# A change to a kernel

A Trainium2 kernel in raw Bass. Each change is traced through the code before it is run; then its result is given, and at the end why.

## The inputs

From the reference program:

~~~python
kernel_name = 'mk_gnn_ffn_d2_gnn_r8_2bf898'
~~~

The reference program's inputs, by name, type and shape:

~~~text
x: float32 [6250, 256]
src: int32 [106250]
dst: int32 [106250]
edge_attr_3: float32 [106250, 3]
L0_gnn_W: float32 [256, 256]
L0_gnn_a_src: float32 [8, 32]
L0_gnn_a_dst: float32 [8, 32]
L0_gnn_edge_W: float32 [256, 3]
L0_gnn_edge_b: float32 [256]
L0_gnn_bias: float32 [256]
L0_ffn_W_fx: float32 [256, 512]
L0_ffn_b_fx: float32 [512]
L0_ffn_W_x: float32 [256, 512]
L0_ffn_b_x: float32 [512]
L0_ffn_W_slice: float32 [64, 64]
L0_ffn_b_slice: float32 [64]
L0_ffn_W_q: float32 [64, 64]
L0_ffn_W_k: float32 [64, 64]
L0_ffn_W_v: float32 [64, 64]
L0_ffn_W_out: float32 [512, 256]
L0_ffn_b_out: float32 [256]
L0_ffn_temperature: float32 [1, 8, 1, 1]
L1_gnn_W_u: float32 [8, 256]
L1_gnn_b_u: float32 [8]
L1_gnn_W_v: float32 [8, 256]
L1_ffn_Wr: float32 [256, 8]
L1_ffn_br: float32 [8]
L1_ffn_ln_g: float32 [8, 256]
L1_ffn_ln_b: float32 [8, 256]
L1_ffn_W1: float32 [8, 256, 1024]
L1_ffn_b1: float32 [8, 1024]
L1_ffn_W2: float32 [8, 1024, 256]
L1_ffn_b2: float32 [8, 256]
~~~

## The kernel

This version passes the check below. Parts that the changes do not touch are left out, as marked.

~~~python
import numpy as np
import concourse.bass as bass
from concourse import mybir
from contextlib import ExitStack
F32 = mybir.dt.float32
BF16 = mybir.dt.bfloat16
I32 = mybir.dt.int32
ALU = mybir.AluOpType
ACT = mybir.ActivationFunctionType
AX = mybir.AxisListType.X
N = 6250
E = 106250
D = 256
H = 8
HD = D // H
P = 125
NT = N // P
EP = E // P
Q = 128
QT = -(-N // Q)
NPAD = QT * Q
QL = N - (QT - 1) * Q
C = 4
# ... lines 24 to 32 left out
LN_EPS = 1e-5
G = 64
FH = 8
X = 8
# ... lines 37 to 44 left out
    def link(self, ins, wait=True):
        ins.then_inc(self.sem, 1)
        self.n += 1
        if wait:
            self.wait()
# ... lines 50 to 57 left out
def over(ap, axis, n):
    a = ap.unsqueeze(axis)
    shape = list(a.shape)
    shape[axis] = n
    return a.broadcast_to(shape)
def peeled(eng, n, body):
    body(0, True)
    with eng.Fori(1, n) as u:
        body(u, False)
# ... lines 67 to 74 left out
    def sb(self, name, shape, dt=F32):
        return self.stack.enter_context(self.nc.sbuf_tensor(name, shape, dt))
    def ps(self, name, shape, dt=F32):
        return self.stack.enter_context(self.nc.psum_tensor(name, shape, dt))
# ... lines 79 to 85 left out
        self.a, self.b, self.rstd, self.nbias = (m.sb(name + s, [p, nt]) for s in ("_na", "_nb", "_rstd", "_nbias"))
    def tile(self, v, t, x):
        return v.bn_stats(self.st[:, bass.ds(t, 1), :].rearrange("p a c -> p (a c)"), x.rearrange("p a c -> p (a c)"))
    def statistics(self, eng, v, x):
        n = self.unroll
        with eng.Fori(0, self.nt // n) as u:
            for r in range(n):
                self.tile(v, n * u + r, x[:, bass.ds(n * u + r, 1), :])
    def variance(self, v, ch, done, ts=slice(None)):
        st = self.st[:, ts, :]
        a, b, rstd, nbias = (ap[:, ts] for ap in (self.a, self.b, self.rstd, self.nbias))
# ... lines 97 to 103 left out
    def scales(self, v, ch, done, ts=slice(None)):
        rstd, nbias = self.rstd[:, ts], self.nbias[:, ts]
        ch.link(v.reciprocal(rstd, rstd))
        v.tensor_tensor(nbias, nbias, rstd, ALU.mult).then_inc(done, 1)
def sort_nodes(nc, K, ins, dr):
    with ExitStack() as stack:
        m = Mem(nc, stack)
        J, R, RB, W, GT, PG, B = 2, 10, 5, 10, 10, 5, 2
# ... lines 112 to 116 left out
        norm = Norm(m, "p")
# ... lines 118 to 128 left out
        ones = m.sb("p_ones", [P, 1], BF16)
# ... lines 130 to 169 left out
        pT = [m.ps(f"o_pT{r}", [128, 2, 256]) for r in range(2)]
# ... lines 171 to 174 left out
        pW = pM[:, 64:128].rearrange("p (k c) -> p k c", k=2)
# ... lines 176 to 179 left out
        rstd, nbias = norm.rstd, norm.nbias
# ... lines 181 to 190 left out
        row_ok = m.sem("o_row_ok"); row_out = [m.sem(f"o_row_out{j}") for j in range(RB)]
# ... lines 192 to 371 left out
                ch.link(v.tensor_scalar(diag[:], K["ident"][0:QT, 0:QT], dmax[:], float(C), ALU.mult, ALU.mult))
# ... lines 373 to 377 left out
                v.tensor_copy(K["end"][:], pC[:, 0, QT:QT + 1])
                v.tensor_scalar(K["sb"][:], pC[:, 2, 0:QT], -3.0, None, ALU.add)
# ... lines 380 to 401 left out
                def normed(u, r):
                    tc = bass.ds(W * u + r, 1)
                    s.activation(xn[:, r % 2, :], x[:, tc, :].rearrange("p a c -> p (a c)"), ACT.Identity,
                                 bias=nbias[:, tc], scale=rstd[:, tc]).then_inc(xn_ok, 1)
                def turned(u, r):
                    act.wait_ge(t_ok, W * u + (r + 1))
                    s.activation(xnT[:, r % 2, :, :], pT[r % 2][:, :, 0:P], ACT.Copy).then_inc(xnT_ok, 1)
# ... lines 409 to 414 left out
                def group(u, first, last_group):
                    for r in range(W):
                        if r < W - 1 or not last_group:
                            normed(u, r + 1)
                        turned(u, r)
                        if r > 0:
                            rows(u, r - 1, first and r - 1 < RB)
                    rows(u, W - 1, False)
# ... lines 423 to 439 left out
                def turn(t, b):
                    pe.wait_ge(xn_ok, t + 1)
                    for k in range(2):
                        last = t_.transpose(pT[b][:, k, 0:P], xn[:, b, k * 128:(k + 1) * 128], K["ident"][0:P, 0:P])
                    last.then_inc(t_ok, 1)
                def product(t, b, early):
                    pe.wait_ge(xnT_ok, t + 1)
                    if not early:
                        pe.sem_inc(pace, 1)
                        pe.wait_ge(row_ok, t - 1)
                    for k in range(2):
                        last = t_.matmul(pH[b][:, 0:D + 2 * H], xnT[:, b, k, :], wx[:, k, :], start=(k == 0), stop=(k == 1))
                    last.then_inc(h_ok, 1)
                def group(u, first, last_group):
                    for r in range(W):
                        if r < W - 1 or not last_group:
                            turn(W * u + (r + 1), (r + 1) % 2)
                        product(W * u + r, r % 2, first and r < 2)
# ... lines 458 to 492 left out
def windows(nc, K, ins, dr, m, dall):
    T = lambda n: m.sem("x_" + n)
# ... lines 495 to 512 left out
    flat = lambda ap: ap.rearrange("p e c -> p (e c)")
# ... lines 514 to 516 left out
    xk = K["x"]
# ... lines 518 to 523 left out
    pW = [m.ps(f"x_pW{k}", [128, 512]) for k in range(2)]
    pB = m.ps("x_pB", [Q, 512])
    w_in = T("w_in"); bxb_ok = T("bxb_ok"); w_ok = T("w_ok"); wch = T("wch")
    g3 = lambda ap: ap.rearrange("p (h g) -> p h g", h=FH)
    def store(eng, who, mine):
# ... lines 529 to 536 left out
        def ends(g):
# ... lines 538 to 554 left out
    with nc.Block() as block:
# ... lines 556 to 631 left out
        def _(act):
# ... lines 633 to 637 left out
            act.dma_start(K["gb"][:], ins["L0_gnn_bias"].unsqueeze(0).broadcast_to([Q, D])).then_inc(w_in, 16)
# ... lines 639 to 641 left out
        def _(sp):
            at = lambda ap: sp.value_load(ap, min_val=0, max_val=CMAX - WIN)
            to = at(K["end"][:])
            sp.wait_ge(tail_ok, 1)
            sp.dma_start(to_slots(to), flat(tailw[:])).then_inc(tail_out, 16)
# ... lines 647 to 649 left out
            with sp.Fori(0, count(sp)) as f:
                sp.wait_ge(more_ok, f + 1)
                sp.sem_inc(pace, 1)
                to = at(mdest[:])
                sp.dma_start(to_slots(to), flat(more[:])).then_inc(more_out, 16)
                sp.wait_ge(more_out, 16 * f + 16)
                sp.sem_inc(stored, 1)
def graph(nc, K, ins, dr, layer):
    first_layer = layer == 0
    vscale = layer == 1
    rows_d, xk = dr[f"rows{layer}"], K["x"]
    L = f"g{layer}_"
    MW = D + H
    with ExitStack() as stack:
# ... lines 664 to 668 left out
        R = 4
        recs = m.sb(L + "recs", [Q, R, REC])
        rows = m.sb(L + "rows", [Q, R, C, RW])
        msg = m.sb(L + "msg", [Q, 2, C, MW])
# ... lines 673 to 675 left out
        accs = m.sb(L + "accs", [Q, MW])
# ... lines 677 to 679 left out
        pA = m.ps(L + "pA", [Q, 2, 512])
        pp = m.ps(L + "pp", [Q, 512])
        if first_layer:
            LW = HD + 2
            ew = m.sb(L + "ew", [128, C, D])
            prod = m.sb(L + "prod", [Q, 2, C * H, LW])
            recT = m.sb(L + "recT", [128, 2, Q])
            pE = m.ps(L + "pE", [Q, 2, C * D])
# ... lines 688 to 700 stand in the diff
        def bounds(eng, t):
            return (eng.value_load(K["ct"][0:1, bass.ds(t, 1)], min_val=0, max_val=CMAX - 2 * WIN),
                    eng.value_load(K["lt"][0:1, bass.ds(t, 1)], min_val=2, max_val=CMAX - WIN))
        def by_tile(eng, body, end):
            def tile(t, lo, last):
                body(t, lo, True, False, False)
                with eng.Fori(lo + 1, last) as i:
                    body(t, i, False, False, False)
                body(t, last, False, True, isinstance(t, int) and t == QT - 1)
                return last
            tile(0, 0, bounds(eng, 0)[1])
            with eng.Fori(1, QT - 1) as t:
                tile(t, *bounds(eng, t))
            end(tile(QT - 1, *bounds(eng, QT - 1)))
        with nc.Block() as block:
            @block.sync
            def _(sp):
                n2 = groups(sp, K)
                if first_layer:
                    sp.wait_ge(w_zero, 2)
                    for j in range(C):
                        sp.dma_start(ew[4 * j + 1:4 * j + 4, j, :], ins["L0_gnn_edge_WT"]).then_inc(w_in, 16)
                        sp.dma_start(ew[REC:REC + 1, j, :], ins["L0_gnn_edge_b"].unsqueeze(0)).then_inc(w_in, 16)
                def load(u, r):
                    sp.dma_start(recs[:, r, :], dr["slots"][:, bass.ds(4 * u + r, 1), :].rearrange("q a c -> q (a c)").bitcast(F32)).then_inc(rec_in[r], 16)
                def relay(u, r):
                    sp.wait_ge(rows_in[r], 16 * C * (u + 1))
# ... lines 728 to 733 stand in the diff
                        if first_layer:
                            sp.wait_ge(recT_ps, 4 * u + (r + 1))
                            sp.sem_inc(pace, 1)
                        load(u + 1, r)
                if first_layer:
                    for r in range(R):
                        sp.wait_ge(rec_in[r], 16 * (n2 + 3))
# ... lines 741 to 745 left out
            def _(pool):
                n2 = groups(pool, K)
                def gather(u, first):
                    for r in range(R):
                        pool.wait_ge(rec_in[r], 16 * u + 16)
                        pool.sem_inc(pace, 1)
                        if not first:
                            pool.wait_ge(msg_ok, 4 * (u - 1) + (r + 1))
# ... lines 754 to 762 left out
            def _(pe):
                t_ = nc.tensor
                n2 = groups(pe, K)
                def transpose(u, r):
                    first = isinstance(u, int) and u == 0 and r == 0
                    u, r = u + r // R, r % R
                    pe.wait_ge(rec_in[r], 16 * u + 16)
                    if not first:
                        pe.sem_inc(pace, 1)
                        pe.wait_ge(recT_ok, 4 * u + r)
                    t_.transpose(pRT[:, 0:Q], recs[:, r, :], K["ident"][:]).then_inc(recT_ps, 1)
                def encode(i, b, early):
                    pe.wait_ge(recT_ok, i + 1)
                    if not early:
                        pe.sem_inc(pace, 1)
                        pe.wait_ge(enc_free, i - 1)
                    for c in range(0, C * D, 512):
                        last = t_.matmul(pE[:, b, c:c + 512], recT[:, b, :], ew[:].rearrange("p c d -> p (c d)")[:, c:c + 512], start=True, stop=True)
                    last.then_inc(enc_ok, 1)
                def aggregate(i, b):
                    pe.wait_ge(msg_ok, i + 1)
                    pe.sem_inc(pace, 1)
                    for j in range(C):
                        t_.matmul(pA[:, b, 0:MW], K["ident"][:], msg[:, b, j, :], start=(j == 0), stop=False)
                    pe.wait_ge(acc_ok, i + 1)
                    t_.matmul(pA[:, b, 0:MW], K["ident"][:], accs[:], start=False, stop=True).then_inc(agg_ok, 1)
# ... lines 789 to 799 stand in the diff
                    pe.wait_ge(w_in, 32 * C)
                    transpose(0, 0)
                    transpose(0, 1)
# ... lines 803 to 810 stand in the diff
                def record(i, b):
                    act.wait_ge(recT_ps, i + 1)
                    act.sem_inc(pace, 1)
                    s.activation(row_of(recT[0:REC, b, :]) if not isinstance(b, int) else recT[0:REC, b, :], pRT[:, 0:Q], ACT.Copy).then_inc(recT_ok, 1)
                def lanes(t, i):
                    act.wait_ge(rows_ok, i + 1)
                    act.sem_inc(pace, 1)
# ... lines 818 to 823 stand in the diff
                        lanes(t + 1 if closes else t, i + 1)
                    act.wait_ge(dd_ok, i + 1)
                    act.sem_inc(pace, 1)
                    if vscale and not (isinstance(i, int) and i == 0):
                        act.wait_ge(agg_ok, i)
                        act.sem_inc(pace, 1)
                    d_ = row_of(dd[:, b2, :])
                    s.activation(by_chunk_head(msg[:, b2, :, :])[:, :, :, HD], d_[:, 0:C * H].rearrange("p (c h) -> p c h", h=H), ACT.Exp)
                    if vscale and opens:
                        s.activation(row_of(cs[:, b2, :]), d_[:, 0:H], ACT.Copy, scale=0.0)
                    elif vscale:
                        s.activation(row_of(cs[:, b2, :]), d_[:, C * H:], ACT.Exp)
                    s.activation(pp[:, 0:C * H], d_[:, 0:C * H], ACT.Exp).then_inc(pp_ok, 1)
# ... lines 837 to 842 stand in the diff
                    of, to = row_of(pA[:, bass.ds((i + 1) % 2, 1), 0:MW]), accs[:]
                    if opens:
                        s.activation(accf[:], of, ACT.Copy).then_inc(cs_ok, 1)
                        s.activation(to, of, ACT.Copy, scale=0.0).then_inc(acc_ok, 1)
                    else:
# ... lines 848 to 850 left out
                        of, to = by_head(of), by_head(to)
                        for h in range(H):
                            last = s.activation(to[:, h, :], of[:, h, :], ACT.Copy, scale=cs[:, 0, h:h + 1])
                        last.then_inc(acc_ok, 1)
                if first_layer:
                    act.wait_ge(w_zero, 3)
                    record(0, 0)
# ... lines 858 to 864 stand in the diff
                NL = 3
                v.memset(al[:], 0.0).then_inc(w_zero, 1)
                if first_layer:
                    v.memset(recT[:], 1.0)
                    v.memset(ew[:], 0.0).then_inc(w_zero, 1)
                v.memset(accs[:], 0.0).then_inc(w_zero, 1 if first_layer else 2)
                dve.wait_ge(w_zero, 3)
                heads = lambda ap: ap.rearrange("p (c h) -> p c h", h=H)
                def products(t, i):
                    dve.wait_ge(enc_ok, i + 1)
                    dve.sem_inc(pace, 1)
                    b2 = bass.ds(i % 2, 1)
                    to = prod[:, b2, :, 0:HD].rearrange("p a (c h) w -> p (a c) h w", h=H)
                    v.scalar_tensor_tensor(to, row_of(pE[:, b2, :]).rearrange("p (c h w) -> p c h w", c=C, h=H), 0.0,
                                           over(by_head(row_of(dall[:, bass.ds(t, 1), 0:D])), 1, C), ALU.max, ALU.mult).then_inc(enc_free, 1)
                def messages(i):
                    b2, b4 = bass.ds(i % 2, 1), bass.ds(i % R, 1)
                    dve.wait_ge(pp_ok, i + 1)
                    dve.sem_inc(pace, 1)
                    if first_layer:
                        to, of, by = by_chunk_head(msg[:, b2, :, :])[:, :, :, 0:HD], by_chunk_head(rows[:, b4, :, 0:D]), over(heads(pp[:, 0:C * H]), 3, HD)
                    else:
                        chans = lambda ap: ap.rearrange("p a c (w h) -> p (a c) w h", h=H)
                        to, of, by = chans(msg[:, b2, :, 0:D]), chans(rows[:, b4, :, 0:D]), over(heads(pp[:, 0:C * H]), 2, HD)
                    v.tensor_tensor(to, of, by, ALU.mult).then_inc(msg_ok, 1)
                def rescale(i):
                    dve.wait_ge(agg_ok, i + 1)
                    dve.sem_inc(pace, 1)
# ... lines 893 to 899 stand in the diff
                        to = row_of(xk[:, bass.ds(t, 1), :])
                        fc.link(v.tensor_tensor(by_head(to), by_head(got)[:, :, 0:HD], over(den[:], 2, HD), ALU.mult))
                        fc.link(v.tensor_tensor(to, to, row_of(dall[:, bass.ds(t, 1), RW:RX]), ALU.add))
# ... lines 903 to 911 stand in the diff
                    ch = Chain(dve, cch, i * NL)
                    alb = row_of(al[:, b2, :])
                    mnb = row_of(al[:, o2, C * H:])
                    sc = alb[:, 0:C * H]
                    if first_layer:
# ... lines 917 to 920 left out
                        ch.link(v.reduce_sum(sc, prod[:, b2, :, :].rearrange("p a g w -> p (a g) w"), axis=AX), wait=False)
                    else:
                        dve.wait_ge(rows_ok, i + 1)
                        dve.sem_inc(pace, 1)
                        ch.link(v.tensor_tensor(heads(sc), rows[:, bass.ds(i % R, 1), :, D:D + H].rearrange("p a c w -> p (a c) w"),
                                                over(row_of(sdst[:, bass.ds(t, 1), :]), 1, C), ALU.add), wait=False)
# ... lines 927 to 930 left out
                    v.tensor_tensor(heads(row_of(dd[:, b2, :])[:, 0:n * H]), heads(alb[:, 0:n * H]), over(mnb, 1, n), ALU.subtract).then_inc(dd_ok, 1)
# ... lines 932 to 941 left out
                    if vscale and opens and not start:
                        dve.wait_ge(agg_ok, i + 1)
                        dve.sem_inc(pace, 1)
                        finish(t - 1, row_of(pA[:, o2, 0:MW]))
                def end(i):
                    if vscale:
                        rescale(i)
                    dve.wait_ge(agg_ok, i + 2)
                    dve.sem_inc(pace, 1)
                    finish(QT - 1, row_of(pA[:, bass.ds(i % 2, 1), 0:MW]))
# ... lines 952 to 954 left out
def paired(eng, n, body):
    body(0, True, False)
    with eng.Fori(1, n - 1) as u:
        body(u, False, False)
    body(n - 1, False, True)
def slice_ffn(nc, K, ins, dr):
    with ExitStack() as stack:
        m = Mem(nc, stack)
        INNER = FH * G
        NU = QT // 2
        x1 = K["x"]
        swT = m.sb("f_swT", [128, 4, QT, Q])
        norm = K["norm0"]
# ... lines 968 to 970 left out
        w_in = m.sem("f_w_in")
# ... lines 972 to 975 left out
        flat = lambda ap: ap.rearrange("p a c -> p (a c)")
        with ExitStack() as s2:
            m2 = Mem(nc, s2)
            T = lambda n: m2.sem("f0_" + n)
# ... lines 980 to 1002 left out
        with ExitStack() as s2:
            m2 = Mem(nc, s2)
            T = lambda n: m2.sem("f1_" + n)
            XB, W = 6, 6
            xn = m2.sb("f1_xn", [Q, XB, D + 1])
            xnT = m2.sb("f1_xnT", [128, 2, 2, Q])
            lg = m2.sb("f1_lg", [Q, 2, INNER])
# ... lines 1010 to 1012 left out
            pT = m2.ps("f1_pT", [128, 2, 128])
# ... lines 1014 to 1019 left out
            with nc.Block() as block:
                @block.tensor
                def _(pe):
                    t_ = nc.tensor
                    def turn(u, r):
                        pe.wait_ge(xn_ok, W * u + (r + 1))
                        if not (isinstance(u, int) and u == 0 and r == 0):
                            pe.sem_inc(pace, 1)
                            pe.wait_ge(xnT_ok, W * u + r)
                        for k in range(2):
                            last = t_.transpose(pT[:, k, 0:Q], xn[:, r % XB, k * 128:(k + 1) * 128], K["ident"][0:Q, 0:Q])
                        last.then_inc(t_ok, 1)
                    def logits(u, r, early):
                        pe.wait_ge(xnT_ok, W * u + (r + 1))
                        if not early:
                            pe.sem_inc(pace, 1)
                            pe.wait_ge(sub_ok, W * u + (r - 1))
                        for k in range(2):
                            last = t_.matmul(pL[r % 2][:], xnT[:, r % 2, k, :], wc[:, k, :], start=(k == 0), stop=(k == 1))
                        last.then_inc(lg_ok, 1)
                    def group(u, first, last_group):
                        for r in range(W + 1 if last_group else W):
# ... lines 1042 to 1046 left out
                            ends = last_group and r == W
# ... lines 1048 to 1063 left out
                def _(act):
                    s = nc.scalar
                    def normed(u, r, early):
                        tc = bass.ds(W * u + r, 1)
                        if not early:
                            act.wait_ge(s_ok, W * u + (r - XB + 1))
                            act.sem_inc(pace, 1)
                        s.activation(xn[:, r % XB, 0:D], flat(x1[:, tc, :]), ACT.Identity, bias=norm.nbias[:, tc],
                                     scale=norm.rstd[:, tc]).then_inc(xn_ok, 1)
                    def turned(u, r):
                        act.wait_ge(t_ok, W * u + (r + 1))
                        s.activation(xnT[:, r % 2, :, :], pT[:, :, 0:Q], ACT.Copy).then_inc(xnT_ok, 1)
                    def keep(u, r):
                        t = W * u + r
                        act.wait_ge(s_ok, t + 1)
                        act.sem_inc(pace, 1)
                        s.activation(swT[:, :, bass.ds(t, 1), :].rearrange("p k a c -> p (k a) c"), pS[:, :, 0:Q], ACT.Copy).then_inc(swT_ok, 1)
# ... lines 1081 to 1128 left out
                    def group(u, first, last_group):
                        for r in range(W + 1 if last_group else W):
                            if r + 1 <= W or not last_group:
                                front(u, r + 1, first and r + 1 < 2)
                            back(u, r, first and r < 2)
# ... lines 1134 to 1245 left out
        with ExitStack() as s2:
            m2 = Mem(nc, s2)
            T = lambda n: m2.sem("f3_" + n)
# ... lines 1249 to 1251 left out
            RB, PB, GT, LAG = 8, 4, 7, 10
            row = m2.sb("f3_row", [Q, RB, RW])
            pY = [m2.ps(f"f3_pY{b}", [Q, 512]) for b in range(PB)]
            pT = [m2.ps(f"f3_pT{b}", [128, 2, 256]) for b in range(2)]
            pU = [m2.ps(f"f3_pU{b}", [Q, 512]) for b in range(2)]
            w_in = T("w_in"); init = T("init"); y_ok = T("y_ok"); y_used = T("y_used"); vch = T("vch")
            tile_ok = T("tile_ok"); stats = T("stats"); sq = T("sq"); rst = T("rst"); xn_ok = T("xn_ok"); t_ok = T("t_ok"); xnT_ok = T("xnT_ok"); u_ok = T("u_ok")
            row_ok = T("row_ok"); row_out = [T(f"row_out{j}") for j in range(RB)]
            ng, last_slot = QT // GT, QT + LAG + 2
            with nc.Block() as block:
# ... lines 1262 to 1278 left out
                def _(pe):
                    t_ = nc.tensor
                    def product(t):
                        if t >= PB:
                            pe.wait_ge(y_used, t - PB + 1)
                        for k in range(4):
                            last = t_.matmul(pY[t % PB][:, 0:D], swT[:, k, t, :], mm[:, k, :], start=(k == 0), stop=(k == 3))
                        last.then_inc(y_ok, 1)
                    def turn(t):
                        pe.wait_ge(xn_ok, t + 1)
                        if t >= 2:
                            pe.wait_ge(xnT_ok, t - 1)
                        for k in range(2):
                            last = t_.transpose(pT[t % 2][:, k, 0:Q], row[:, t % RB, k * 128:(k + 1) * 128], K["ident"][:])
                        last.then_inc(t_ok, 1)
# ... lines 1294 to 1310 left out
                def _(act):
# ... lines 1312 to 1316 left out
                    def normed(t):
                        act.wait_ge(rst, t // GT + 1)
                        if t >= RB:
                            act.wait_ge(row_out[t % RB], 16 * (t // RB))
                        s.activation(row[:, t % RB, 0:D], x1[:, t, :], ACT.Identity, bias=norm.nbias[:, t:t + 1],
                                     scale=norm.rstd[:, t:t + 1]).then_inc(xn_ok, 1)
                    def turned(t):
                        act.wait_ge(t_ok, t + 1)
                        if t >= 2:
                            act.wait_ge(u_ok, t - 1)
                        s.activation(xnT[:, t % 2, :, :], pT[t % 2][:, :, 0:Q], ACT.Copy).then_inc(xnT_ok, 1)
# ... lines 1328 to 1336 left out
                def _(dve):
                    v = nc.vector
                    ch = Chain(dve, vch)
                    def update(t):
# ... lines 1341 to 1343 left out
                        norm.tile(v, t, x1[:, t:t + 1, :]).then_inc(tile_ok, 1)
                    def ready(t):
                        dve.wait_ge(u_ok, t + 1)
                        v.tensor_copy(K["sdst"][:, t, :], pU[t % 2][:, H:2 * H])
                        v.tensor_tensor(row[:, t % RB, D:RW], pU[t % 2][:, 0:2 * H], bu[:], ALU.add).then_inc(row_ok, 1)
                    for p in range(last_slot):
# ... lines 1350 to 1358 left out
                        if p == LAG:
                            dve.wait_ge(w_in, 48)
                        if 0 <= p - LAG - 1 < QT:
                            ready(p - LAG - 1)
def experts(nc, K, ins, dr, out):
    with ExitStack() as stack:
        m = Mem(nc, stack)
        NU = QT // 2
        flat = lambda ap: ap.rearrange("p a c -> p (a c)")
# ... lines 1368 to 1376 left out
        with ExitStack() as s2:
            m2 = Mem(nc, s2)
# ... lines 1379 to 1391 stand in the diff
            hot = [m2.sb(f"e0_hot{k}", [Q, QT, X]) for k in range(2)]
            both = m2.sb("e0_both", [Q, QT, X])
# ... lines 1394 to 1396 left out
            tot = lg[:].rearrange("p t e -> p (t e)").rearrange("p (e t) -> p e t", e=X)
# ... lines 1398 to 1402 left out
            ends = m2.sb("e0_ends", [Q, X])
# ... lines 1404 to 1418 left out
            at_lo = m2.sb("e0_at_lo", [Q, B, Q])
            at_hi = m2.sb("e0_at_hi", [Q, B, MT])
# ... lines 1421 to 1439 stand in the diff
                    for to, nm in ((gl, "L1_ffn_ln_g"), (bl, "L1_ffn_ln_b"), (b1, "L1_ffn_b1")):
                        sp.dma_start(to[:], ins[nm].rearrange("e (k p) -> p e k", p=128), allow_slow_non_contiguous=True).then_inc(w2_in, 16)
# ... lines 1442 to 1444 left out
                    kept = dr["tok"][1:1 + NPAD, :].rearrange("(t q) c -> q t c", q=Q)
                    for g in range(QT // GT):
                        sp.wait_ge(row_ok, GT * (g + 1))
                        sp.dma_start(kept[:, g * GT:(g + 1) * GT, :], xall[:, g * GT:(g + 1) * GT, :]).then_inc(tok_out, 16)
                    sp.wait_ge(tok_out, 16 * (QT // GT + 1))
                    sp.wait_ge(w2_in, 16 * (X + 3))
# ... lines 1451 to 1477 stand in the diff
                    t_.matmul(pR[:, 0:F], K["tri"][:], full, start=True, stop=True)
                    t_.matmul(pR[:, F:F + X], K["tri"][0:QL, :], both[0:QL, QT - 1, :], start=True, stop=True)
                    t_.matmul(pC[:, 0:F], K["ones"][:], full, start=True, stop=True)
                    t_.matmul(pC[:, F:F + X], K["ones"][0:QL, :], both[0:QL, QT - 1, :], start=True, stop=True).then_inc(r_ok, 1)
# ... lines 1482 to 1487 left out
                @block.scalar
                def _(act):
# ... lines 1490 to 1544 stand in the diff
                        ch.link(v.reduce_max(best[k][:], src[:], axis=AX))
                        ch.link(v.tensor_tensor(tmp[:], src[:], over(best[k][:], 2, X), ALU.is_lt))
                        ch.link(v.scalar_tensor_tensor(tmp[:], tmp[:], float(X), over(iota_e[:], 1, QT), ALU.mult, ALU.add))
                        ch.link(v.tensor_reduce(pick[:], tmp[:], AX, ALU.min))
                        ch.link(v.tensor_tensor(hot[k][:], over(iota_e[:], 1, QT), over(pick[:], 2, X), ALU.is_equal))
                        if k == 0:
# ... lines 1551 to 1559 stand in the diff
                    v.tensor_copy(xall[:, :, D], K["pt"][:, :, 0])
                    v.tensor_copy(xall[:, :, D + 1], wgt0[:])
                    v.memset(xall[:, :, D + 3], 0.0)
                    v.tensor_tensor(xall[:, :, D + 2], best[1][:], wgt0[:], ALU.mult).then_inc(meta_ok, 1)
# ... lines 1564 to 1587 left out
                    for t in range(QT):
                        for k in range(2):
# ... lines 1590 to 1593 left out
                            v.tensor_scalar(at_hi[:, s % B, :], iota_q[:, 0:MT], hi[k][:, t:t + 1], code[k][:, t:t + 1], ALU.is_equal, ALU.mult).then_inc(at_ok, 1)
# ... lines 1595 to 1623 left out
        with ExitStack() as s2:
            m2 = Mem(nc, s2)
            T = lambda n: m2.sem("e1_" + n)
            b2 = K["x"][:, 0:X, :]
# ... lines 1628 to 1653 left out
            with nc.Block() as block:
# ... lines 1655 to 1706 left out
                def _(pe):
# ... lines 1708 to 1717 left out
                    def hidden(u, b):
                        t = 2 * u + b
                        early = isinstance(t, int) and t < 2
# ... lines 1721 to 1742 left out
                    def group(u, first, last_group):
                        for b in range(2):
                            t = 2 * u + b
                            if b == 0 or not last_group:
                                hidden(u + b, 1 - b)
                            if not last_group:
                                rows_turn(u + 1, b)
                            outputs(t, b, expert(pe, t))
# ... lines 1751 to 1755 left out
                def _(act):
# ... lines 1757 to 1778 left out
                    def group(u, first, last_group):
                        for b in range(2):
                            t = 2 * u + b
                            if not last_group:
                                affine(t + 2, b)
                            if b == 0 or not last_group:
                                units(t + 1, 1 - b)
# ... lines 1786 to 1790 left out
                def _(dve):
                    v = nc.vector
                    dve.wait_ge(b_in, 16)
                    def keep(u, b):
# ... lines 1795 to 1806 left out
                    def group(u, first, last_group):
                        for b in range(2):
# ... lines 1809 to 1814 left out
                            v.tensor_tensor(ys[:, b, :], pY[b][:], flat(b2[:, bass.ds(e, 1), :]), ALU.add).then_inc(sch, 1)
# ... lines 1816 to 1818 left out
                            v.tensor_scalar(ys[:, b, :], ys[:, b, :], wgt[:, b:b + 1], None, ALU.mult).then_inc(ys_ok, 1)
# ... lines 1820 to 1828 left out
def layouts(inputs):
    T = np.ascontiguousarray
# ... lines 1831 to 1837 left out
def program(nc, ins, out):
    with ExitStack() as stack:
        m = Mem(nc, stack)
        K = {"ident": m.sb("k_ident", [128, 128]), "tri": m.sb("k_tri", [128, 128]), "ones": m.sb("k_ones", [128, 128]),
             "iota64": m.sb("k_iota64", [128, NB]), "pt": m.sb("k_pt", [Q, QT, 4], I32), "rp": m.sb("k_rp", [Q, QT]),
             "deg": m.sb("k_deg", [Q, QT]), "ct": m.sb("k_ct", [1, QT + 2], I32),
             "lt": m.sb("k_lt", [1, QT], I32), "wt": m.sb("k_wt", [1, QT + 2], I32), "cap": m.sb("k_cap", [Q, QT]), "end": m.sb("k_end", [1, 1], I32), "sb": m.sb("k_sb", [1, QT], I32), "dc": m.sb("k_dc", [1, QT], I32)}
# ... lines 1845 to 1852 left out
        K["sdst"] = m.sb("k_sdst", [Q, QT, H])
        with ExitStack() as s2:
            m2 = Mem(nc, s2)
            K["gb"] = m2.sb("k_gb", [Q, D])
            K["wc"] = m2.sb("k_wc", [128, 2, FH * G])
            K["bc"] = m2.sb("k_bc", [Q, FH * G])
# ... lines 1859 to 1864 stand in the diff
        "L0_ffn_W_fx", "L0_ffn_b_fx", "L0_ffn_b_x", "L0_ffn_W_slice", "L0_ffn_b_slice", "L0_ffn_W_q", "L0_ffn_W_k",
        "L0_ffn_W_v", "L0_ffn_W_out", "L0_ffn_b_out", "L0_ffn_temperature", "L1_gnn_b_u", "L1_ffn_Wr", "L1_ffn_br",
# ... lines 1867 to 1881 left out
~~~

## The check

Each version is built for the chip and then run in the instruction-level simulator with its race detector on. The run must end, and the outputs must be finite and agree with the reference within bounds. A version can fail by a data race, a semaphore race, a deadlock, NaN or inf, wrong values, a read of memory that it has not written, or a refusal by the build. The simulator fills memory that was never written with NaN and refuses most reads of bytes that still belong to an earlier tile.

## Change 1, to the kernel above

~~~diff
--- before.py
+++ after.py
@@ -688,13 +688,17 @@
             pRT = m.ps(L + "pRT", [REC, 512])
             gb, norm = K["gb"], K["norm0"]
         else:
-            sdst = K["sdst"]
+            sdst, norm, wr, raw = K["sdst"], K["norm1"], K["wr"], K["raw"]
             fin = m.sb(L + "fin", [Q, D])
+            turned = m.sb(L + "turned", [128, 2, Q])
+            pT = m.ps(L + "pT", [128, 2, 256])
+            pG = m.ps(L + "pG", [Q, 512])
         S = lambda n: m.sem(L + n)
         rec_in = [S(f"rec_in{r}") for r in range(R)]; rows_in = [S(f"rows_in{r}") for r in range(R)]
         rows_ok = S("rows_ok"); w_in = S("w_in"); w_zero = S("w_zero"); pace = S("pace"); cch = S("cch"); fch = S("fch")
         recT_ps = S("recT_ps"); recT_ok = S("recT_ok"); enc_ok = S("enc_ok"); enc_free = S("enc_free"); lane_ok = S("lane_ok")
         dd_ok = S("dd_ok"); pp_ok = S("pp_ok"); cs_ok = S("cs_ok"); msg_ok = S("msg_ok"); acc_ok = S("acc_ok"); agg_ok = S("agg_ok"); x_ok = S("x_ok")
+        wr_in = S("wr_in"); turn_ok = S("turn_ok"); turned_ok = S("turned_ok"); routed = S("routed"); kept = S("kept"); moved = S("moved")
         row_of = lambda ap: ap.rearrange("p a h -> p (a h)")
         by_head = lambda ap: ap.rearrange("p (h w) -> p h w" if first_layer else "p (w h) -> p h w", h=H)
         by_chunk_head = lambda ap: ap.rearrange("p a c (h w) -> p (a c) h w" if first_layer else "p a c (w h) -> p (a c) h w", h=H)
@@ -728,6 +732,8 @@
                     sp.sem_inc(rows_ok, 1)
                 for r in range(R):
                     load(0, r)
+                if not first_layer:
+                    sp.dma_start(wr[:], ins["L1_ffn_Wr"].rearrange("(k p) e -> p k e", p=128)).then_inc(wr_in, 16)
                 with sp.Fori(0, n2 + (2 if first_layer else 1)) as u:
                     for r in range(R):
                         relay(u, r)
@@ -789,11 +795,44 @@
                 def group(u, first):
                     for r in range(R):
                         i = 4 * u + r
-                        if first_layer:
-                            encode(i + 2, r % 2, False)
-                            transpose(u, r + 3)
+                        encode(i + 2, r % 2, False)
+                        transpose(u, r + 3)
                         if not (first and r == 0):
                             aggregate(i - 1, (r - 1) % 2)
+                def total(i):
+                    b2 = bass.ds(i % 2, 1)
+                    sums = row_of(pA[:, b2, 0:MW])
+                    pe.wait_ge(msg_ok, i + 1)
+                    pe.sem_inc(pace, 1)
+                    for j in range(C):
+                        t_.matmul(sums, K["ident"][:], row_of(msg[:, b2, j, :]), start=(j == 0), stop=False)
+                    pe.wait_ge(acc_ok, i + 1)
+                    pe.sem_inc(pace, 1)
+                    t_.matmul(sums, K["ident"][:], accs[:], start=False, stop=True).then_inc(agg_ok, 1)
+                def turn(t):
+                    pe.wait_ge(x_ok, t + 1)
+                    pe.sem_inc(pace, 1)
+                    for k in range(2):
+                        last = t_.transpose(pT[:, k, 0:Q], fin[:, k * 128:(k + 1) * 128], K["ident"][:])
+                    last.then_inc(turn_ok, 1)
+                def route(t):
+                    pe.wait_ge(turned_ok, t + 1)
+                    pe.sem_inc(pace, 1)
+                    pe.wait_ge(kept, t + 1)
+                    pe.sem_inc(pace, 1)
+                    for k in range(2):
+                        last = t_.matmul(pG[:, 0:X], turned[:, k, :], wr[:, k, :], start=(k == 0), stop=(k == 1))
+                    last.then_inc(routed, 1)
+                def body(t, i, opens, closes, ends):
+                    before = closes and not (isinstance(t, int) and t == 0)
+                    if before:
+                        turn(t - 1)
+                    total(i)
+                    if before:
+                        route(t - 1)
+                def end(i):
+                    turn(QT - 1)
+                    route(QT - 1)
                 pe.wait_ge(w_zero, 3)
                 t_.matmul(pA[:, 1, 0:MW], K["ident"][:], accs[:], start=True, stop=True).then_inc(agg_ok, 1)
                 if first_layer:
@@ -803,8 +842,13 @@
                     encode(0, 0, True)
                     transpose(0, 2)
                     encode(1, 1, True)
-                peeled(pe, n2 + 2, group)
-                aggregate(4 * n2 + 7, 1)
+                    peeled(pe, n2 + 2, group)
+                    aggregate(4 * n2 + 7, 1)
+                else:
+                    t_.matmul(pG[:, 0:X], K["ident"][:], accs[:, 0:X], start=True, stop=True).then_inc(routed, 1)
+                    pe.sem_inc(turn_ok, 1)
+                    pe.wait_ge(wr_in, 16)
+                    by_tile(pe, body, end)
             @block.scalar
             def _(act):
                 s = nc.scalar
@@ -818,6 +862,18 @@
                     to = prod[:, bass.ds(i % 2, 1), :, :].rearrange("p a (c h) w -> p (a c) h w", h=H)
                     s.activation(to[:, :, :, HD], rows[:, bass.ds(i % R, 1), :, D:D + H].rearrange("p a c w -> p (a c) w"), ACT.Copy)
                     s.activation(to[:, :, :, HD + 1], over(row_of(dall[:, bass.ds(t, 1), D + H:RW]), 1, C), ACT.Copy).then_inc(lane_ok, 1)
+                def move(t):
+                    act.wait_ge(x_ok, t + 1)
+                    act.sem_inc(pace, 1)
+                    s.activation(row_of(xk[:, bass.ds(t, 1), :]), fin[:], ACT.Copy).then_inc(moved, 1)
+                def flip(t):
+                    act.wait_ge(turn_ok, t + 2)
+                    act.sem_inc(pace, 1)
+                    s.activation(turned[:], pT[:, :, 0:Q], ACT.Copy).then_inc(turned_ok, 1)
+                def keep(t):
+                    act.wait_ge(routed, t + 2)
+                    act.sem_inc(pace, 1)
+                    s.activation(row_of(raw[:, bass.ds(t + 1, 1), :]), pG[:, 0:X], ACT.Copy).then_inc(kept, 1)
                 def body(t, i, opens, closes, ends):
                     b2 = bass.ds(i % 2, 1)
                     if first_layer and not ends:
@@ -837,6 +893,11 @@
                     if first_layer:
                         record(i + 3, bass.ds((i + 1) % 2, 1))
                     if vscale:
+                        if closes and not (isinstance(t, int) and t == 0):
+                            move(t - 1)
+                            flip(t - 1)
+                        if opens and not (isinstance(t, int) and t == 0):
+                            keep(t - 2)
                         return
                     act.wait_ge(agg_ok, i + 1)
                     act.sem_inc(pace, 1)
@@ -858,7 +919,15 @@
                     record(1, 1)
                     record(2, 0)
                     lanes(0, 0)
-                by_tile(act, body, lambda n: None)
+                if vscale:
+                    act.sem_inc(moved, 1)
+                def end(i):
+                    if vscale:
+                        keep(QT - 2)
+                        move(QT - 1)
+                        flip(QT - 1)
+                        keep(QT - 1)
+                by_tile(act, body, end)
             @block.vector
             def _(dve):
                 v = nc.vector
@@ -893,7 +962,7 @@
                     of = by_head(row_of(pA[:, bass.ds((i + 1) % 2, 1), 0:MW]))
                     v.tensor_tensor(by_head(accs[:]), of, over(row_of(cs[:, bass.ds(i % 2, 1), :]), 2, HD + 1), ALU.mult).then_inc(acc_ok, 1)
                 def finish(t, got):
-                    fc = Chain(dve, fch, (5 if first_layer else 3) * t)
+                    fc = Chain(dve, fch, (5 if first_layer else 4) * t)
                     fc.link(v.tensor_scalar(den[:], by_head(got)[:, :, HD], 1e-10, None, ALU.max))
                     fc.link(v.reciprocal(den[:], den[:]))
                     if first_layer:
@@ -903,9 +972,13 @@
                         fc.link(v.tensor_tensor(to, to, gb[:], ALU.add))
                         norm.tile(v, t, xk[:, bass.ds(t, 1), :]).then_inc(x_ok, 1)
                     else:
+                        dve.wait_ge(moved, t + 1)
+                        dve.sem_inc(pace, 1)
+                        dve.wait_ge(turn_ok, t + 1)
+                        dve.sem_inc(pace, 1)
                         fc.link(v.tensor_tensor(heads(fin[:]), heads(got[:, 0:D]), over(den[:], 1, HD), ALU.mult))
-                        to = row_of(xk[:, bass.ds(t, 1), :])
-                        v.tensor_tensor(to, to, fin[:], ALU.add).then_inc(x_ok, 1)
+                        fc.link(v.tensor_tensor(fin[:], fin[:], row_of(xk[:, bass.ds(t, 1), :]), ALU.add))
+                        norm.tile(v, t, fin[:].unsqueeze(1)).then_inc(x_ok, 1)
                 def body(t, i, opens, closes, ends):
                     start = isinstance(i, int) and i == 0
                     b2, o2 = bass.ds(i % 2, 1), bass.ds((i + 1) % 2, 1)
@@ -1379,13 +1452,11 @@
             T = lambda n: m2.sem("e0_" + n)
             x3 = K["x"]
             xall = m2.sb("e0_xall", [Q, QT, XW])
-            xt = xall[:, :, 0:D]
-            xrow = m2.sb("e0_xrow", [Q, 2, D])
             GT = 7
-            norm1, norm2 = Norm(m2, "e0a", Q, QT, 7), Norm(m2, "e0b", Q, QT, 7)
-            wr = m2.sb("e0_wr", [128, 2, X])
+            norm1, wr, raw = K["norm1"], K["wr"], K["raw"][:, 1:1 + QT, :]
+            scale = m2.sb("e0_scale", [Q, QT])
+            bias = m2.sb("e0_bias", [Q, QT])
             br = m2.sb("e0_br", [Q, X])
-            xtT = m2.sb("e0_xtT", [128, 2, 2, Q])
             lg = m2.sb("e0_lg", [Q, QT, X])
             l2 = m2.sb("e0_l2", [Q, QT, X])
             tmp = m2.sb("e0_tmp", [Q, QT, X])
@@ -1421,19 +1492,17 @@
             code_i = m2.sb("e0_code_i", [Q, MT], I32)
             second_i = m2.sb("e0_second_i", [Q, MT], I32)
             pL = m2.ps("e0_pL", [Q, 512])
-            pT = [m2.ps(f"e0_pT{b}", [128, 2, 128]) for b in range(2)]
-            pG = [m2.ps(f"e0_pG{b}", [Q, X]) for b in range(2)]
+            pW = m2.ps("e0_pW", [Q, 512])
             pR = m2.ps("e0_pR", [Q, 512])
             pC = m2.ps("e0_pC", [Q, 512])
             w_in = T("w_in"); x_out = T("x_out"); iotas = T("iotas")
             vch = T("vch"); stats1 = T("stats1"); sq1 = T("sq1"); rst1 = T("rst1"); stats2 = T("stats2"); sq2 = T("sq2"); rst2 = T("rst2")
-            xt_ok = T("xt_ok"); t_ok = T("t_ok"); xtT_ok = T("xtT_ok"); g_ok = T("g_ok"); g_used = T("g_used"); pace = T("pace")
+            sums_ok = T("sums_ok")
             both_ok = T("both_ok"); r_ok = T("r_ok"); e_in = T("e_in"); e_out = T("e_out"); row_ok = T("row_ok"); meta_ok = T("meta_ok"); pad_ok = T("pad_ok"); tok_out = T("tok_out")
             at_ok = T("at_ok"); listed = T("listed"); pch = T("pch")
             with nc.Block() as block:
                 @block.sync
                 def _(sp):
-                    sp.dma_start(wr[:], ins["L1_ffn_Wr"].rearrange("(k p) e -> p k e", p=128)).then_inc(w_in, 16)
                     sp.dma_start(br[:], ins["L1_ffn_br"].unsqueeze(0).broadcast_to([Q, X])).then_inc(w_in, 16)
                     for e in range(X):
                         sp.dma_start(w2[:, e, :, :], ins["L1_ffn_W2"][e].rearrange("(k p) o -> p k o", p=128)).then_inc(w2_in, 16)
@@ -1451,27 +1520,9 @@
                 @block.tensor
                 def _(pe):
                     t_ = nc.tensor
-                    pe.wait_ge(w_in, 32)
-                    def turn(t, b):
-                        pe.wait_ge(xt_ok, t + 1)
-                        for k in range(2):
-                            last = t_.transpose(pT[b][:, k, 0:Q], xrow[:, b, k * 128:(k + 1) * 128], K["ident"][0:Q, 0:Q])
-                        last.then_inc(t_ok, 1)
-                    def product(t, b, early):
-                        pe.wait_ge(xtT_ok, t + 1)
-                        if not early:
-                            pe.sem_inc(pace, 1)
-                            pe.wait_ge(g_used, t - 1)
-                        for k in range(2):
-                            last = t_.matmul(pG[b][:], xtT[:, b, k, :], wr[:, k, :], start=(k == 0), stop=(k == 1))
-                        last.then_inc(g_ok, 1)
-                    def group(u, first, last_group):
-                        for b in range(3 if last_group else 2):
-                            if b < 2 or not last_group:
-                                turn(2 * u + (b + 1), (b + 1) % 2)
-                            product(2 * u + b, b % 2, first)
-                    turn(0, 0)
-                    paired(pe, NU, group)
+                    for k in range(2):
+                        last = t_.matmul(pW[:, 0:X], K["ones"][:], wr[:, k, :], start=(k == 0), stop=(k == 1))
+                    last.then_inc(sums_ok, 1)
                     pe.wait_ge(both_ok, 1)
                     full = both[:, 0:QT - 1, :].rearrange("p t e -> p (t e)")
                     F = (QT - 1) * X
@@ -1490,55 +1541,35 @@
                     s = nc.scalar
                     act.wait_ge(stats1, 1)
                     s.activation(norm1.rstd[:], norm1.rstd[:], ACT.Sqrt).then_inc(sq1, 1)
-                    act.wait_ge(rst1, 1)
-                    def normed(t, b):
-                        tc = bass.ds(t, 1)
-                        s.activation(xrow[:, b, :], flat(x3[:, tc, :]), ACT.Identity, bias=norm1.nbias[:, tc], scale=norm1.rstd[:, tc])
-                        s.activation(flat(xt[:, tc, :]), flat(x3[:, tc, :]), ACT.Identity, bias=norm1.nbias[:, tc],
-                                     scale=norm1.rstd[:, tc]).then_inc(xt_ok, 1)
-                    def turned(t, b, early):
-                        act.wait_ge(t_ok, t + 1)
-                        if not early:
-                            act.sem_inc(pace, 1)
-                            act.wait_ge(g_ok, t - 1)
-                        s.activation(xtT[:, b, :, :], pT[b][:, :, 0:Q], ACT.Copy).then_inc(xtT_ok, 1)
-                    def group(u, first, last_group):
-                        for b in range(3 if last_group else 2):
-                            if b < 2 or not last_group:
-                                normed(2 * u + (b + 1), (b + 1) % 2)
-                            turned(2 * u + b, b % 2, first)
-                    normed(0, 0)
-                    paired(act, NU, group)
                     act.wait_ge(stats2, 1)
-                    s.activation(norm2.rstd[:], norm2.rstd[:], ACT.Sqrt).then_inc(sq2, 1)
+                    s.activation(scale[:], scale[:], ACT.Sqrt).then_inc(sq2, 1)
+                    act.wait_ge(rst2, 1)
+                    for t in range(QT):
+                        s.activation(xall[:, t, 0:D], x3[:, t, :], ACT.Identity, bias=bias[:, t:t + 1],
+                                     scale=scale[:, t:t + 1]).then_inc(row_ok, 1)
                     act.wait_ge(e_in, 1)
                     s.activation(best[1][:], best[1][:], ACT.Exp).then_inc(e_out, 1)
-                    act.wait_ge(rst2, 1)
-                    for t in range(QT):
-                        s.activation(xall[:, t, 0:D], xall[:, t, 0:D], ACT.Identity, bias=norm2.nbias[:, t:t + 1],
-                                     scale=norm2.rstd[:, t:t + 1]).then_inc(row_ok, 1)
                 @block.vector
                 def _(dve):
                     v = nc.vector
                     ch = Chain(dve, vch)
-                    norm1.statistics(dve, v, x3)
-                    ch.link(v.memset(norm1.a[:], 0.0))
                     norm1.variance(v, ch, stats1)
                     dve.wait_ge(sq1, 1)
                     norm1.scales(v, ch, rst1)
-                    dve.wait_ge(w_in, 32)
-                    def logits(t, b):
-                        dve.wait_ge(xt_ok, t + 1)
-                        norm2.tile(v, t, xt[:, bass.ds(t, 1), :])
-                        dve.wait_ge(g_ok, t + 1)
-                        dve.sem_inc(pace, 1)
-                        v.tensor_tensor(lg[:, bass.ds(t, 1), :].rearrange("p a c -> p (a c)"), pG[b][:], br[:], ALU.add).then_inc(g_used, 1)
-                    with dve.Fori(0, NU) as u:
-                        for b in range(2):
-                            logits(2 * u + b, b)
-                    logits(QT - 1, 0)
-                    ch.link(v.memset(norm2.a[:], 0.0))
-                    norm2.variance(v, ch, stats2)
+                    ch.link(v.tensor_tensor(scale[:], norm1.a[:], norm1.rstd[:], ALU.mult))
+                    ch.link(v.tensor_tensor(scale[:], scale[:], norm1.rstd[:], ALU.mult))
+                    v.tensor_scalar(scale[:], scale[:], LN_EPS, None, ALU.add).then_inc(stats2, 1)
+                    dve.wait_ge(sums_ok, 1)
+                    dve.wait_ge(w_in, 16)
+                    dve.wait_ge(rst1, 1)
+                    v.tensor_tensor(lg[:], raw, over(norm1.rstd[:], 2, X), ALU.mult)
+                    ch.link(v.tensor_tensor(tmp[:], over(pW[:, 0:X], 1, QT), over(norm1.nbias[:], 2, X), ALU.mult))
+                    ch.link(v.tensor_tensor(tmp[:], tmp[:], over(br[:], 1, QT), ALU.add))
+                    dve.wait_ge(sq2, 1)
+                    ch.link(v.reciprocal(scale[:], scale[:]))
+                    v.tensor_tensor(bias[:], norm1.nbias[:], scale[:], ALU.mult)
+                    ch.link(v.tensor_tensor(lg[:], lg[:], tmp[:], ALU.add))
+                    v.tensor_tensor(scale[:], scale[:], norm1.rstd[:], ALU.mult).then_inc(rst2, 1)
                     dve.wait_ge(iotas, 5)
                     src = lg
                     for k in range(2):
@@ -1551,9 +1582,7 @@
                             ch.link(v.scalar_tensor_tensor(l2[:], hot[0][:], -BIG, lg[:], ALU.mult, ALU.add))
                             src = l2
                     v.tensor_tensor(both[:], hot[0][:], hot[1][:], ALU.add).then_inc(both_ok, 1)
-                    dve.wait_ge(sq2, 1)
                     v.tensor_tensor(best[1][:], best[1][:], best[0][:], ALU.subtract).then_inc(e_in, 1)
-                    norm2.scales(v, ch, rst2)
                     dve.wait_ge(e_out, 1)
                     ch.link(v.tensor_scalar(wgt0[:], best[1][:], 1.0, None, ALU.add))
                     ch.link(v.reciprocal(wgt0[:], wgt0[:]))
@@ -1859,6 +1888,9 @@
             K["norm0"] = Norm(m2, "k_f", Q, QT, 7)
             graph(nc, K, ins, dr, 0)
             slice_ffn(nc, K, ins, dr)
+        K["norm1"] = Norm(m, "k_e", Q, QT, 7)
+        K["wr"] = m.sb("k_wr", [128, 2, X])
+        K["raw"] = m.sb("k_raw", [Q, 1 + QT, X])
         graph(nc, K, ins, dr, 1)
         experts(nc, K, ins, dr, out)
 _INS = ["x", "src", "dst", "edge_attr_3", "L0_gnn_W", "L0_gnn_a_src", "L0_gnn_a_dst", "L0_gnn_edge_b", "L0_gnn_bias",
~~~

### Trace

1. The hunks in order.
   - Graph names: layer 1 takes norm1, wr and raw. It adds SBUF `turned`, PSUM `pT` and `pG`, and semaphores wr_in, turn_ok, turned_ok, routed, kept, moved.
   - SP: loads wr in layer 1, with wr_in 16.
   - PE: layer 1 moves from `peeled` to `by_tile` with total/turn/route. It adds an initial matmul into pG reading `accs[:, 0:X]` (routed 1) and a sem_inc of turn_ok.
   - ACT: move, flip, keep and a new `end`.
   - DVE `finish`: chain base 4, waits on moved and turn_ok, sum left in fin, bn_stats on fin.
   - experts e0: the router loop and norm2 become whole-tensor arithmetic, and pT/pG become pW.
   - program: norm1, wr (64 B), raw (1600 B) per partition.

2. PSUM in layer 1: pA is 2 banks, pp 1, pT 2*256*4 = 2048 B so 1, pG 1. That is 5 of 8, and e0 shows four one-bank tensors. SBUF growth is about 1.6 KB for raw, 1 KB for turned, and 49*6*4 = 1176 B plus four 196 B vectors for norm1. A complete sum cannot be formed, and the growth is small.

3. Do the PE trips match the other engines? Old PE aggregated chunks 0..4*n2+7 by static parity. New PE runs the same `by_tile` as ACT and DVE, so `total(i)` runs once per body with bank i%2. For i=0 it waits msg_ok 1 and acc_ok 1, and its last matmul makes agg_ok 2. At the end agg_ok is i+2, exactly what DVE `end` waits for. `row_of(msg[:, b2, j, :])` has shape [Q, MW], which fits.

4. Is fin reused safely? finish(0) needs moved 1 (ACT's initial inc) and turn_ok 1 (PE's initial inc). x_ok becomes 1. At the close of tile 1, PE turn(0) makes turn_ok 2 and ACT move(0) makes moved 2. finish(1) waits for both at 2. finish(48) waits moved 49 and turn_ok 49, reached by move(47) and turn(47). The reads and the rewrite of fin are ordered. The chain has four links (max, reciprocal, mult, add), matching `4 * t`.

5. Are turned, pT and pG reused safely? keep(-1), at the opening of tile 1, waits routed 1, writes raw slot 0 and makes kept 1. route(0) waits turned_ok 1 and kept 1, then routed is 2. keep(0) waits 2 and writes slot 1. flip(1) follows keep(0) on ACT, so route(0) has finished reading turned. turn(1) follows route(0), which waited turned_ok 1, so pT is free. At the end: keep(47) waits 49; flip(48) waits turn_ok 50; route(48) needs turned_ok 49 and kept 49; keep(48) waits 50 and writes slot 49, the last of 50.

6. Can the new waits form a cycle? At the close of tile t, PE turn(t-1) waits x_ok t, made by DVE at the opening of t. That finish needs moved t and turn_ok t, both made at the close of t-1 or initially. ACT flip(t-1) needs PE turn(t-1), which follows total(last-1). That total needs only messages and rescale of last-1, whose pp_ok ACT has already given. keep(t-2) needs route(t-2), behind total of the previous last chunk, whose pp is also already given. No cycle is visible.

7. The initial matmuls on PE need the same care. The order is: wait w_zero 3; `t_.matmul(pA[:, 1, 0:MW], K["ident"][:], accs[:], ...).then_inc(agg_ok, 1)`; then, in the else branch, `t_.matmul(pG[:, 0:X], K["ident"][:], accs[:, 0:X], ...).then_inc(routed, 1)`. Who overwrites accs next? In layer 1 it is DVE `rescale(0)`. It waits `agg_ok, i + 1` = 1, reads pA bank 1 and writes `accs[:]`. Value 1 is given by the first matmul alone. The pG matmul comes later, and its completion is announced only in routed.

8. Does something else bring DVE behind the pG matmul before rescale(0)? The chunk 0 dd path waits rows_ok, which comes from SP relays of Pool gathers. messages(0) waits pp_ok from ACT. ACT at i=0 waits dd_ok; at i=1 it adds agg_ok 1. The first ACT wait on routed is in keep(-1) at tile 1. The first DVE wait on turn_ok is in finish(0) at tile 1, and even that increment is `pe.sem_inc`, a sequencer increment. The Trainium skill's PSUM page says such an increment only means prior instructions were dispatched. PE's total(0) follows the pG matmul, but its agg_ok 2 is not what rescale(0) waits for. The lines around the rescale call are left out; the printed waits of rescale give no order. So a PE read of accs columns 0..7 and the DVE write of accs have no edge between them. In time, chunk 0 waits for DMA gathers, so the bytes are probably read long before. A detector that goes by ordering would still report it.

9. e0. PE forms column sums of wr in pW with ones. wr landed before layer 1's PE passed wr_in 16, and a block end separates them. DVE waits sums_ok, w_in 16 (only the br load now shown) and rst1. lg becomes raw*rstd + nbias*sum + br, the same logits by algebra. scale goes to var*rstd^2 + eps, then sqrt (stats2, sq2), then reciprocal; bias = nbias*scale is read before scale is multiplied by rstd. That needs norm1.a to hold the variance after `variance`, whose body is left out. ACT waits rst2 before using both. raw slots 1..49 are all written by step 5.

10. Is the unlinked write of lg safe? It is followed by two linked instructions and a linked add reading it. VectorE is strict FIFO by the skill's TensorE page, and waits on later instructions stand between. This closes. The unlinked bias is likewise followed by two more instructions before rst2 is given.

11. Weighing: the tile handshakes, counts and algebra close. The one open item is step 7: accs is read by the added pG matmul after the only increment that releases DVE to overwrite it. The values could not suffer, since raw slot 0 is never used, but the check has a race detector. The forecast is a data race on accs at the start of layer 1. Some doubt remains over whether the detector goes by ordering or by timing.

Verdict before the run: it fails with a data race (chance of passing: 40 in 100).

### Result

The version failed with a data race.

~~~text
RaceCondition: Single-core race (core 0)
WRITE(g1_accs) without proper synchronization with prior op READ(g1_accs) which is PE instruction #3322, but this WRITE is only synchronized with PE instructions through #3321.
Prior Instruction I-9588 :  PE Matmult out=[dt.float32@g1_pG_set:[[512, 128], [1, 8]]] in=[dt.float32@g1_accs_set:[[264, 128], [1, 8]], dt.float32@k_ident_set:[[128, 128], [1, 128]]] start_tensor_calc=True stop_tensor_calc=True tile_size=(128, 128) tile_position=(0, 0)  update:S[g1_routed]++1
Current Instruction I-10579 : DVE TensorTensor out=[dt.float32@g1_accs_set:[[264, 128], [1, 8], [8, 33]]] in=[dt.float32@g1_pA_set:R[DVE_tmp_10584][[1024, 128], [1, 8], [8, 33]], dt.float32@g1_cs_set:R[DVE_tmp_10594][[16, 128], [1, 8], [0, 33]]] op=AluOpType.mult  update:S[g1_acc_ok]++1
~~~

## Trying a fix

Steps 7 and 8 found this fault. The read g1_accs is PE #3322, the opening matmul into g1_pG with g1_routed; the write I-10579 is rescale's, synchronized only through #3321, the pA matmul whose agg_ok releases it. A repair must remove that read or announce it before agg_ok; constant ident serves, since raw slot 0 is unused.

~~~diff
--- before.py
+++ after.py
@@ -846,5 +846,5 @@
                     aggregate(4 * n2 + 7, 1)
                 else:
-                    t_.matmul(pG[:, 0:X], K["ident"][:], accs[:, 0:X], start=True, stop=True).then_inc(routed, 1)
+                    t_.matmul(pG[:, 0:X], K["ident"][:], K["ident"][:, 0:X], start=True, stop=True).then_inc(routed, 1)
                     pe.sem_inc(turn_ok, 1)
                     pe.wait_ge(wr_in, 16)
~~~

The opening pG matmul then reads only ident, which the preceding matmul already uses and no printed line of the graph rewrites. Its finite result goes to raw slot 0, outside the slice that experts reads, and routed still starts at 1. No count or space changes. The remaining risk is a later fault hidden by this early stop, chiefly in e0, where the body of variance is left out and the memset of norm1.a is gone. A pass is likely. Chance of passing: 84 in 100.

The patched version passed the check.

The pass confirms that no race remains on accs and no later fault shows in the check; the patched version was not run on a chip. The patch cures the fault and adds no wait. It gives up only the zeros in unused raw slot 0. "A repair must remove that read or announce it before agg_ok" is too narrow: a DVE wait for routed 1 before `rescale(0)` would also order the write.

## Why change 1 failed

The deciding rule comes from the message: a write must be ordered after the completion of every earlier read of the same bytes. Before the change, the pA matmul was the last PE read of accs before `rescale(0)`, and its agg_ok covered it.

The missing edge is real on a chip too, but by the code no result depends on the values read: experts takes `K["raw"][:, 1:1 + QT, :]`, and `route(0)` restarts pG with `start=(k == 0)`. No chip run was made.

The trace in hindsight. The forecast of a data race was right. Step 7 decided it, and step 8 looked for another edge and found none.

Step 10 miscounts: "followed by two linked instructions and a linked add reading it". Three linked instructions (two on tmp, then the reciprocal) and the unlinked bias multiply stand between. The conclusion survives.

Step 8 rested on the left-out call of rescale, and step 9 on the left-out body of `variance`. The message settles the first; the patched version, which keeps the same e0 code and passes, settles the second for values. The message also settles the doubt in step 11: the detector reports a missing order, however late the gathers make the write.

To carry over. When an instruction is added that reads a buffer beside one whose increment releases the buffer's next writer, check that this wait, or another that the writer is ordered after, also covers the added read, even when the value read is a throwaway.
